# A change to a kernel

A Trainium2 kernel in raw Bass. Each change is traced through the code before it is run; then its result is given, and at the end why.

## The inputs

From the reference program:

~~~python
kernel_name = 'mk_conv_attn_hybrid_d4_conv_nchw256_r4_0a10c4'
~~~

The reference program's inputs, by name, type and shape:

~~~text
x: float32 [8, 64, 16, 16]
L0_conv_w_off: float32 [27, 64, 3, 3]
L0_conv_b_off: float32 [27]
L0_conv_w_dcn: float32 [64, 64, 3, 3]
L0_conv_b_dcn: float32 [64]
L1_conv_phi_w: float32 [24, 256]
L1_conv_phi_b: float32 [24]
L1_conv_rms_w: float32 [256]
L1_conv_alpha_pre: float32 [1]
L1_conv_alpha_post: float32 [1]
L1_conv_alpha_res: float32 [1]
L1_conv_conv_w: float32 [64, 64, 3, 3]
L1_conv_conv_b: float32 [64]
L2_attn_w_qkv: float32 [64, 1536]
L2_attn_w_proj: float32 [512, 64]
L2_attn_b_proj: float32 [64]
L2_ffn_Wg: float32 [64, 8]
L2_ffn_bg: float32 [8]
L2_ffn_W1: float32 [8, 64, 256]
L2_ffn_b1: float32 [8, 256]
L2_ffn_W2: float32 [8, 256, 64]
L2_ffn_b2: float32 [8, 64]
L3_attn_Wp: float32 [32, 64]
L3_attn_bp: float32 [32]
L3_attn_Wg: float32 [1, 32]
L3_ffn_gate_w: float32 [64, 16]
L3_ffn_gate_b: float32 [16]
L3_ffn_w1: float32 [16, 64, 128]
L3_ffn_w2: float32 [16, 64, 128]
L3_ffn_w3: float32 [16, 128, 64]
~~~

## The kernel

This version passes the check below. Parts that the changes do not touch are left out, as marked.

~~~python
from contextlib import ExitStack
import numpy as np
import concourse.bass as bass
from concourse import mybir
ALU = mybir.AluOpType
ACT = mybir.ActivationFunctionType
AX = mybir.AxisListType
F32 = mybir.dt.float32
F32R = mybir.dt.float32r
B, C, HH, WW = 8, 64, 16, 16
S = HH * WW
P = 128
J = B // 2
PT = S // P
NP = J * PT
NT = 2 * NP
TAPS = 9
NOFF = 3 * TAPS
PADW = WW + 2
STREAMS = 4
NPHI = 2 * STREAMS + STREAMS * STREAMS
SINKHORN = 20
HEADS = 8
HPAIRS = HEADS // 2
# ... lines 25 to 30 left out
EPS5 = 1e-5
def layout(*fields):
    at, where = 0, {}
    for name, width in fields:
# ... lines 35 to 37 left out
CONST, NCONST = layout(("ident", P), ("pair_mean", P), ("half_mean", P), ("base", PT * 2 * TAPS), ("grid", WW),
# ... lines 39 to 43 left out
WAT, NWAT = layout(("q", HPAIRS * 2 * C), ("k", HPAIRS * C), ("v", HPAIRS * 2 * C), ("p", HPAIRS * C))
W128, NW128 = layout(("b1", 2 * E2), ("w2_2", 2 * E2 * C), ("w3", E3 * C), ("b2", E2 // 2))
ROWS, NROWS = layout(("b_off", NOFF), ("b_proj", C), ("bg2", E2), ("bp", A3), ("wg", A3), ("bg3", E3),
                     ("phi_b", NPHI), ("alpha", 3))
CHUNK = 4
# ... lines 49 to 129 left out
def hybrid_kernel(nc, x, w64, wcv, wat, w128, wexp, rows, consts, out):
    with ExitStack() as ctx:
        def sem(name):
            return ctx.enter_context(nc.semaphore(name))
        def tensor(stack, name, *shape, dtype=F32):
            return stack.enter_context(nc.sbuf_tensor(name, [P, *shape], dtype))
        PS = ctx.enter_context(nc.psum_tensor("PS", [P, 8, 512], F32))
        def sb(name, *shape, dtype=F32):
            return tensor(ctx, name, *shape, dtype=dtype)
        cst = sb("cst", NCONST)
        wc = sb("wc", NW64)
        wk = sb("wk", NW128)
        rw = sb("rw", NROWS)
        score_arena = sb("score_arena", 9 * 384 + 774)
        w_off = score_arena[:, 2592:3078].rearrange("p (k n) -> p k n", k=TAPS)
        w_conv = score_arena[:, 3078:4230].rearrange("p (k n) -> p k n", k=TAPS)
        G2 = score_arena[:, 1296:2592].rearrange("p (j y x) -> p j y x", j=J, y=PADW)
        X = sb("X", J, S)
        X1 = sb("X1", J, S)
        stat = sb("stat", J, 6)
        mv = sb("mv", 2, J, 2)
        gmv = sb("gmv", J, 2)
        small = sb("small", 64)
        T = sb("T", NT, C)
        Y = sb("Y", NT, C)
# ... lines 155 to 160 stand in the diff
        sw = sb("sw", 2 * (E2 + A3 + E3), dtype=F32R)
        coord = sb("coord", NT, 2 * TAPS)
        mask = sb("mask", NT, TAPS)
        weff = sb("weff", NPHI)
        phr = sb("phr", STREAMS, NPHI)
        PB = sb("PB", B)
        cf = sb("cf", NPHI)
        M = sb("M", STREAMS, STREAMS)
        mn = sb("mn", STREAMS)
        V = sb("V", 3)
        V3 = sb("V3", J, 3)
# ... lines 172 to 183 left out
        with ExitStack() as early:
            hats_t = tensor(early, "hats", NT, 2 * TAPS, WW)
            U = tensor(early, "U", NT, TAPS * C)
            wa = tensor(early, "wa", NWAT)
# ... lines 188 to 194 left out
            with ExitStack() as first:
                G = tensor(first, "G", J, S)
                GHP = tensor(first, "GHP", J, PADW, PADW, dtype=F32R)
                GLP = tensor(first, "GLP", J, PADW, PADW, dtype=F32R)
                WO = tensor(first, "WO", TAPS, 4 * NOFF, dtype=F32R)
                OT = tensor(first, "OT", J, S)
# ... lines 201 to 207 stand in the diff
        pr8 = sb("pr8", CHUNK, E2 * C)
        stage = sb("stage", NEXP)
# ... lines 210 to 228 left out
        SW = {"wg2": (0, E2), "wp": (E2, A3), "wg3": (E2 + A3, E3)}
        SMALL64 = slice(W64["wg2"].start, W64["wg3"].stop)
        def w_(name, h=None):
            return wc[:, W64[name]] if h is None else wc[h * C:(h + 1) * C, W64[name]]
# ... lines 233 to 239 stand in the diff
        wat_loaded = sem("wat_loaded")
        w128_loaded = sem("w128_loaded")
        block_zeroed = sem("block_zeroed")
        off_block_loaded = sem("off_block_loaded")
# ... lines 244 to 250 left out
        var_ready = sem("var_ready")
        sd_ready = sem("sd_ready")
        norm_ready = sem("norm_ready")
        g_ready = sem("g_ready")
        ghp_ready = sem("ghp_ready")
        glp_ready = sem("glp_ready")
        wo_ready = sem("wo_ready")
# ... lines 258 to 261 left out
        table_loaded = sem("table_loaded")
# ... lines 263 to 286 left out
        logits_ready = sem("logits_ready")
        gates_ready = sem("gates_ready")
        v3_ready = sem("v3_ready")
        v3_diag_ready = sem("v3_diag_ready")
        cb_ready = sem("cb_ready")
        cb_copied = sem("cb_copied")
        scaled_conv_ready = sem("scaled_conv_ready")
        conv_added = sem("conv_added")
        conv_ready = sem("conv_ready")
        x2_ready = sem("x2_ready")
# ... lines 297 to 302 stand in the diff
        misc_free = sem("misc_free")
        side_filled = sem("side_filled")
        side_free = sem("side_free")
        lnvar_ready = sem("lnvar_ready")
        lninv_ready = sem("lninv_ready")
        y2_ready = sem("y2_ready")
        centered_ready = sem("centered_ready")
        qh_copied = sem("qh_copied")
# ... lines 311 to 339 left out
        TAP_STEPS = J * TAPS
        T_BANKS = (1, 2, 3, 4, 0, 7)
# ... lines 342 to 349 stand in the diff
                sp.dma_start(w_off[h * C:(h + 1) * C, :, h * NOFF:(h + 1) * NOFF],
                             wcv[:, WCV["w_off"]].rearrange("c (t o) -> c t o", t=TAPS)).then_inc(off_block_loaded, 16)
            for h in range(2):
                sp.dma_start(wc[h * C:(h + 1) * C, :], w64).then_inc(w64_loaded, 16)
            sp.wait_ge(block_zeroed, 2)
            for h in range(2):
                sp.dma_start(w_conv[h * C:(h + 1) * C, :, h * C:(h + 1) * C],
                             wcv[:, WCV["w_conv"]].rearrange("c (t o) -> c t o", t=TAPS)).then_inc(conv_block_loaded, 16)
            sp.dma_start(wa[:], wat).then_inc(wat_loaded, 16)
            sp.dma_start(wk[:], w128).then_inc(w128_loaded, 16)
            def store(c):
                sp.wait_ge(misc_free, FILL["oT", c] + 1)
                for h in range(2):
                    for pt in range(PT):
                        sp.dma_start(out[h * J + c, :, pt * P:(pt + 1) * P], X[pt * C:(pt + 1) * C, c, h * P:(h + 1) * P]).then_inc(stored, 16)
# ... lines 365 to 371 stand in the diff
                    sp.dma_start(stage[h * C:(h + 1) * C, :], wexp[m]).then_inc(stage_loaded, 16)
            sp.wait_ge(scores_ready, STEPS - HEADS)
            for u in range(UNITS2 + UNITS3):
                m, c, p = unit_of(u)
                if p == 0:
                    E = (E2, E3)[m]
                    sp.wait_ge(misc_free, FILL[("tB", "tD")[m], c] + 1)
                    sp.dma_start(gate_store[m, c, 0:E], gate_rows[0:E, c % 2]).then_inc(gate_stored, 16)
                    sp.wait_ge(gate_stored, 16 * (4 * m + c + 1))
                if u >= WIDE:
                    sp.wait_ge(combined, u - WIDE + 1)
                for i in range(2):
                    sp.dma_start(gate_wide[i * C:(i + 1) * C, u % WIDE, :],
                                 gate_store[m, c, 2 * p + i:2 * p + i + 1, :].to_broadcast([C, CW])).then_inc(gate_spread[u % WIDE], 16)
# ... lines 386 to 390 left out
        def _(pool):
            nc.gpsimd.memset(gs[:], 0.0).then_inc(gs_zeroed, 1)
            steps = [0]
            def step(ins):
                ins.then_inc(pool_step, 1)
                steps[0] += 1
            def settle():
                pool.wait_ge(pool_step, steps[0])
# ... lines 399 to 417 left out
            pool.wait_ge(gates_ready, 2)
            pool.wait_ge(table_loaded, 1)
# ... lines 420 to 425 left out
            step(nc.gpsimd.tensor_scalar(V[0:B, 2:3], gs[0:B, 1, 2:3], 0.5, None, ALU.mult))
            settle()
            step(nc.gpsimd.tensor_tensor(V[0:B, 1:2], gs[0:B, 0, 2:3], V[0:B, 2:3], ALU.mult))
            settle()
            nc.gpsimd.tensor_tensor(V3[0:B, :, 1:3], V[0:B, 1:3].unsqueeze(1).to_broadcast([B, J, 2]),
                                    cst[0:B, CONST["sel_image"]].unsqueeze(2).to_broadcast([B, J, 2]), ALU.mult).then_inc(v3_ready, 1)
# ... lines 432 to 440 stand in the diff
                cols = slice(4 * c, 4 * c + 4)
                nc.gpsimd.tensor_tensor(lnst[:, 2, cols], lnst[:, 1, cols], c_("neg_half"), ALU.pow).then_inc(lninv_ready, 1)
            def ln_scale(c):
                ln_power(c)
                pool.wait_ge(lninv_ready, norms[0])
                ts = slice(4 * c, 4 * c + 4)
                nc.gpsimd.tensor_tensor(Y[:, ts], Y[:, ts], lnst[:, 2, ts].unsqueeze(2).to_broadcast([P, CHUNK, C]), ALU.mult).then_inc(yn_ready, 1)
# ... lines 448 to 469 left out
            def add_unit(u):
# ... lines 471 to 476 left out
                nc.gpsimd.tensor_tensor(acc[:, c % 2], acc[:, c % 2], weighted[:, u % 2], ALU.add).then_inc(acc_added, 1)
                sums[0] += 1
            def split_stage(m):
                pool.wait_ge(stage_loaded, 32 * (m + 1))
                for at in range(0, NEXP, PIECE):
                    step(nc.gpsimd.tensor_copy(WH[:, m, at:at + PIECE], stage[:, at:at + PIECE]))
                settle()
                for at in range(0, NEXP, PIECE):
                    nc.gpsimd.tensor_tensor(WL[:, m, at:at + PIECE], stage[:, at:at + PIECE], WH[:, m, at:at + PIECE].bitcast(F32),
                                            ALU.subtract).then_inc(stage_split, 1)
            pool.wait_ge(rows_loaded, 16)
            def add_proj_bias(c, n):
# ... lines 489 to 498 stand in the diff
                    ln_power(c)
                if i == 1 and a >= 1:
                    pool.wait_ge(heads_normed, 2 * a)
                    settle()
                    fold(pr8[:, 2 * ((a - 1) % 2):2 * ((a - 1) % 2) + 2], HEADS * C, slice(2 * (a - 1), 2 * a))
# ... lines 504 to 530 left out
            for r in range(UNITS3):
# ... lines 532 to 544 left out
                if r == 17:
                    ln_scale(3)
                if r == 21:
# ... lines 548 to 565 stand in the diff
                if j == 0:
                    act.wait_ge(w64_loaded, 32)
# ... lines 568 to 573 stand in the diff
                act.wait_ge(offset_conv_ready, r + 1)
                nc.scalar.activation(OT[0:4 * NOFF, 2 * r:2 * r + 2, :].rearrange("p j n -> p (j n)"), PS[0:4 * NOFF, 5 + r, :],
                                     ACT.Copy).then_inc(ot_ready, 1)
            def u_copy(n):
                act.wait_ge(u_ready, n + 1)
                slot = 1 + 2 * (n % 3)
                nc.scalar.activation(U[:, n, :].rearrange("p (a n) -> p a n", a=2), PS[:, slot:slot + 2, 0:288],
                                     ACT.Copy).then_inc(u_copied, 1)
# ... lines 582 to 597 left out
            for i in range(TAP_STEPS):
                if i >= ST_TAPS:
                    act.wait_ge(tap_done, i - ST_TAPS + 1)
                for h in range(2):
                    m = 2 * i + h
                    act.wait_ge(st_ready, m + 1)
                    nc.scalar.activation(ST[:, i % ST_TAPS, h].rearrange("p t s -> p (t s)"), PS[:, T_BANKS[m % 6], :],
                                         ACT.Copy).then_inc(st_copied, 1)
                if i % TAPS in (2, 5) and i < TAP_STEPS - TAPS:
                    hat(i // TAPS + 1, i % TAPS // 5)
# ... lines 608 to 615 stand in the diff
            act.wait_ge(w64_loaded, 32)
            nc.scalar.activation(CB[:, :, 1:3], cbp, ACT.Copy).then_inc(cb_copied, 1)
            nc.scalar.activation(bb[:], cbp[:, :, 1], ACT.Copy, scale=w_("conv_b")).then_inc(cb_copied, 1)
            act.wait_ge(cb_copied, 2)
            for j in range(J):
                act.wait_ge(conv_ready, j // 2 + 1)
# ... lines 622 to 630 stand in the diff
                    act.wait_ge(side_filled, SIDE[name] + 1)
                else:
                    act.wait_ge(misc_filled, FILL[name] + 1)
                bank = PS[:, 2 if on_side(name) else 7, :]
                if kind == "q":
                    nc.scalar.activation(QH[:, a % 2, 2 * i:2 * i + 2, :].rearrange("p g n -> p (g n)"), bank, ACT.Copy).then_inc(qh_copied, 1)
                else:
                    nc.scalar.activation(VV[:, a % 2, i, :], bank, ACT.Copy).then_inc(side_free if on_side(name) else misc_free, 1)
            def copy_probs(v):
                act.wait_ge(pT_ready, v + 1)
# ... lines 641 to 646 stand in the diff
                if s < STEPS:
                    a, g = divmod(s, HEADS)
# ... lines 649 to 653 left out
                    for qt in range(PT):
                        cols = slice(0, P) if qt == 0 else slice(P, 3 * P)
                        ins = nc.scalar.activation(PR[:, s % 3, cols], MS[:, s % 3, cols], ACT.Exp, bias=nmx[:, s % 3, qt:qt + 1],
                                                   scale=-1.0, accum_out=rsum[:, a % 2, qt, g:g + 1])
# ... lines 658 to 669 left out
            def y_high(c, twice):
                scaled[0] += 1
                act.wait_ge(yn_ready, scaled[0])
                ts = slice(4 * c, 4 * c + 4)
# ... lines 674 to 685 left out
            def copy_rows(name, c):
# ... lines 687 to 689 left out
                E = E2 if name == "tB" else E3
                act.wait_ge(misc_filled, FILL[name, c] + 1)
                nc.scalar.activation(gate_rows[0:E, c % 2], PS[0:E, 7, :], ACT.Copy).then_inc(misc_free, 1)
            for n in range(4 * UNITS2):
# ... lines 694 to 698 left out
                nc.scalar.activation(hid[:, n % 4], PS[:, HID_BANKS[n % 4], :], ACT.Gelu,
                                     bias=wk[:, W128["b1"]][:, r:r + 1]).then_inc(gelu_done, 1)
# ... lines 701 to 727 left out
        def _(dve):
            steps = [0]
            def step(ins):
                ins.then_inc(dve_step, 1)
# ... lines 732 to 759 stand in the diff
            def apply_norm(n, src, dst):
# ... lines 761 to 770 stand in the diff
                dve.wait_ge(ghp_ready, j + 1)
# ... lines 772 to 782 stand in the diff
            step(nc.vector.tensor_tensor(phr[:], w_("phi").rearrange("p (n o) -> p n o", n=STREAMS),
                                         w_("rms").unsqueeze(2).to_broadcast([P, STREAMS, NPHI]), ALU.mult))
            step(nc.vector.tensor_tensor(c_("base").rearrange("p (a k) -> p a k", a=PT), c_("base").rearrange("p (a k) -> p a k", a=PT),
                                         rw[:, ROWS["b_off"]][:, 0:2 * TAPS].unsqueeze(1).to_broadcast([P, PT, 2 * TAPS]), ALU.add))
            settle()
            step(nc.vector.tensor_reduce(weff[:], phr[:].rearrange("p n o -> p o n"), AX.X, ALU.add))
# ... lines 789 to 808 left out
            def hat_diff(j):
                nc.vector.tensor_tensor(chunk(j), coord[:, 4 * j:4 * j + 4].rearrange("p t k -> p (t k)").unsqueeze(2).to_broadcast([P, 8 * TAPS, WW]),
                                        c_("grid").unsqueeze(1).to_broadcast([P, 8 * TAPS, WW]), ALU.subtract).then_inc(hat_diff_ready, 1)
# ... lines 812 to 814 left out
            def x1_image(j):
                dve.wait_ge(tap_done, TAPS * (j + 1))
# ... lines 817 to 823 stand in the diff
                hx = chunk(j).rearrange("p (k c) q -> p c k q", c=2)[:, 1]
                step(nc.vector.tensor_tensor(hx, hx, mask[:, 4 * j:4 * j + 4].rearrange("p t k -> p (t k)").unsqueeze(2).to_broadcast([P, 4 * TAPS, WW]),
                                             ALU.mult))
# ... lines 827 to 829 left out
                for t in range(TAPS // TRIPLE):
# ... lines 831 to 833 left out
                    for b in range(2 * PT):
                        hk = hats[:, 4 * j + b].rearrange("p (k c) q -> p c k q", c=2)[:, :, TRIPLE * t:TRIPLE * (t + 1)]
                        nc.vector.tensor_tensor(prods[unit % 2][:, b].rearrange("p k (a b) -> p k a b", a=HH),
                                                hk[:, 0].unsqueeze(3).to_broadcast([P, TRIPLE, HH, WW]),
                                                hk[:, 1].unsqueeze(2).to_broadcast([P, TRIPLE, HH, WW]), ALU.mult).then_inc(prod_ready, 1)
# ... lines 839 to 843 left out
                    if t == 1 and j >= 1:
                        x1_image(j - 1)
# ... lines 846 to 856 stand in the diff
            step(nc.vector.reciprocal(small[:, 24:24 + J], small[:, 8:8 + J]))
            settle()
            dve.wait_ge(pads_zeroed, 4)
            for h in range(2):
                hs = slice(h * C, (h + 1) * C)
                nc.vector.tensor_tensor(PB[hs, h * J:(h + 1) * J], pooled[hs], small[hs, 24:24 + J], ALU.mult).then_inc(pb_ready, 1)
# ... lines 863 to 888 stand in the diff
            def second_residual(j):
                dve.wait_ge(conv_added, j + 1)
                nc.vector.scalar_tensor_tensor(img(X1)[:, j], G2[:, j, 1:HH + 1, 1:WW + 1], CB[:, j, 0:1],
                                               img(X1)[:, j], ALU.mult, ALU.add).then_inc(x2_ready, 1)
# ... lines 893 to 898 left out
            norms = [0]
            def ln_center(c):
                ts = slice(4 * c, 4 * c + 4)
# ... lines 902 to 904 left out
                nc.vector.scalar_tensor_tensor(Y[:, ts], lnst[:, 0, ts].unsqueeze(2).to_broadcast([P, CHUNK, C]), -1.0 / C, T[:, ts],
                                               ALU.mult, ALU.add).then_inc(centered_ready, 1)
            def ln_variance(c):
                ts = slice(4 * c, 4 * c + 4)
                norms[0] += 1
                dve.wait_ge(centered_ready, norms[0])
                step(nc.vector.tensor_tensor(Y2[:, ts, 0:C], Y[:, ts], Y[:, ts], ALU.mult))
                settle()
                step(nc.vector.tensor_reduce(lnst[:, 1, ts], Y2[:, ts, 0:C], AX.X, ALU.add))
                settle()
                nc.vector.tensor_scalar(lnst[:, 1, ts], lnst[:, 1, ts], 1.0 / C, EPS5, ALU.mult, ALU.add).then_inc(lnvar_ready, 1)
            def ln_stats(c):
                ln_center(c)
                ln_variance(c)
            outs, lows = [0], [0]
# ... lines 920 to 925 stand in the diff
                step(nc.vector.tensor_copy(Y2[:, ts, 0:C].bitcast(F32R), Y[:, ts]))
                if twice:
                    step(nc.vector.tensor_copy(Y2[:, ts, 2 * C:3 * C].bitcast(F32R), Y[:, ts]))
                settle()
                nc.vector.tensor_tensor(Y2[:, ts, C:2 * C], Y[:, ts], Y2[:, ts, 0:C], ALU.subtract).then_inc(y2_ready, 1)
            def ln_low(c):
                ts = slice(4 * c, 4 * c + 4)
# ... lines 933 to 935 left out
                nc.vector.tensor_tensor(Y2[:, ts, C:2 * C], Y[:, ts], Y2[:, ts, 0:C], ALU.subtract).then_inc(y2_ready, 1)
            def ln_evac(name, c):
                dve.wait_ge(misc_filled, FILL[name, c] + 1)
                nc.vector.tensor_copy((YX if name[0] == "z" else YTs)[:, c * CW:(c + 1) * CW], PS[:, 7, :]).then_inc(misc_free, 1)
# ... lines 940 to 948 stand in the diff
                _, a, i = name
                queries[0] += 1
# ... lines 951 to 955 left out
                nc.vector.tensor_tensor(QL[:, a % 2, 2 * i:2 * i + 2, :].rearrange("p g n -> p (g n)"), PS[:, 2 if on_side(name) else 7, :],
                                        QH[:, a % 2, 2 * i:2 * i + 2, :].rearrange("p g n -> p (g n)").bitcast(F32),
                                        ALU.subtract).then_inc(side_free if on_side(name) else misc_free, 1)
            def normalise(a, hq):
                hh = slice(4 * hq, 4 * hq + 4)
                dve.wait_ge(probs_ready, HEADS * a + 4 * hq + 4)
# ... lines 962 to 970 left out
            def take_logits(name, c, bias, E):
                lg = tg[:, 0, 0:CHUNK * E].rearrange("p (t e) -> p t e", e=E)
                bank = PS[:, 7, 0:2 * CHUNK * E].rearrange("p (t r e) -> p r t e", r=2, e=E)
# ... lines 974 to 981 left out
            def first_max(src, m, hot, E):
                _, key, _, _, _, _, _, mk, _ = top_views(E)
# ... lines 984 to 993 left out
            def top_first(name, c, E):
                lg, _, h1, _, _, m1, _, _, _ = top_views(E)
                dve.wait_ge(misc_free, FILL[name, c] + 1)
                first_max(lg, m1, h1, E)
            def top_second(E):
                lg, _, h1, l2, df, m1, m2, _, _ = top_views(E)
# ... lines 1000 to 1002 left out
                nc.vector.tensor_tensor(df, m2, m1, ALU.subtract).then_inc(top_diff_ready, 1)
            def top_gate(c, E):
                _, _, h1, l2, _, _, _, mk, w1 = top_views(E)
# ... lines 1006 to 1010 left out
                step(nc.vector.reciprocal(w1, w1))
                settle()
                step(nc.vector.tensor_tensor(mk, ex, w1, ALU.mult))
                settle()
                step(nc.vector.tensor_tensor(h1, h1, wide(w1, E), ALU.mult))
                step(nc.vector.tensor_tensor(l2, l2, wide(mk, E), ALU.mult))
# ... lines 1017 to 1025 stand in the diff
                    if what[0] == "q":
                        query_remainders(what)
                    elif what[0] in ("yA", "yB", "zB"):
# ... lines 1029 to 1033 left out
            for s in range(STEPS):
# ... lines 1035 to 1038 left out
                nc.vector.tensor_tensor_reduce(MS[:, s % 3, 0:P], PS[:, s % 2, 0:P], c_("causal")[:, P:2 * P], -SCALE, 1e30,
                                               ALU.add, ALU.min, nmx[:, s % 3, 0:1])
                nc.vector.tensor_tensor_reduce(MS[:, s % 3, P:3 * P], PS[:, s % 2, P:3 * P], c_("causal"), -SCALE, 1e30,
                                               ALU.add, ALU.min, nmx[:, s % 3, 1:2]).then_inc(masked_ready, 1)
                if s >= 1:
                    take_fills(s - 1)
                if g == 3 and a >= 1:
                    normalise(a - 1, 1)
                if g == 7:
                    normalise(a, 0)
                if s in (2, 17, 25):
                    ln_center({2: 1, 17: 2, 25: 3}[s])
                if s in (3, 18, 26):
                    ln_variance({3: 1, 18: 2, 26: 3}[s])
                if s in (5, 20, 30):
                    ln_out({5: 1, 20: 2, 30: 3}[s], False)
# ... lines 1055 to 1068 left out
            def combine(u):
# ... lines 1070 to 1078 left out
                to = weighted[:, u % 2] if p else acc[:, c % 2]
# ... lines 1080 to 1096 left out
            def window_bias(c):
                dve.wait_ge(misc_filled, FILL["pC", c] + 1)
                bank = PS[:, 7, 0:2 * CHUNK * A3].rearrange("p (t r a) -> p r t a", r=2, a=A3)
# ... lines 1100 to 1116 left out
            def window_add(c):
                bank = PS[:, 7, 0:CHUNK * (C + 1)].rearrange("p (t c) -> p t c", c=C + 1)
# ... lines 1119 to 1244 left out
        def _(pe):
            mm = nc.tensor.matmul
            def keep_awake(bank, times, width):
                for _ in range(times):
                    mm(PS[:, bank, 0:width], ident, cst[:, 0:width], start=True, stop=True)
# ... lines 1250 to 1270 left out
            for ip in range(NP):
                j, pt = divmod(ip, PT)
                for h in range(2):
# ... lines 1274 to 1279 left out
                    hs = slice(h * C, (h + 1) * C)
# ... lines 1281 to 1320 left out
            mm(PS[:, 3, 0:J], c_("half_mean"), small[:, 20:20 + J], start=True, stop=True).then_inc(q_ready, 1)
            pe.wait_ge(conv_block_loaded, 32)
            def conv(r):
                pe.wait_ge(g_ready, J + 2 * r + 2)
# ... lines 1325 to 1330 left out
            mm(PS[0:B, 3, 0:NPHI], PB[:], weff[:], start=True, stop=True).then_inc(coef_ready, 1)
            conv(0)
            pe.wait_ge(v3_ready, 1)
            spread = cst[0:B, CONST["sel_half"]]
# ... lines 1335 to 1353 stand in the diff
            def take(*name):
                assert FILLS[fills[0]] == name, (FILLS[fills[0]], name)
# ... lines 1356 to 1362 stand in the diff
                take("xT", j)
                for pt in range(PT):
                    ins = nc.tensor.transpose(PS[:, 7, pt * P:(pt + 1) * P], X1[:, j, pt * P:(pt + 1) * P], ident)
                ins.then_inc(misc_filled, 1)
            yts = [0]
            def transpose_y(name, c):
                at = C if name[0] == "z" else 0
# ... lines 1370 to 1375 left out
            def project(name):
# ... lines 1377 to 1381 left out
                bank = 2 if on_side(name) else 7
# ... lines 1383 to 1391 left out
            def small_projection(name, c, weight, width):
                take(name, c)
                at, n = SW[weight][0], 2 * width
# ... lines 1395 to 1420 left out
            def result(c):
                pe.wait_ge(misc_free, FILL["fE", c] + 1)
                take("oT", c)
                for h in range(2):
                    t = 4 * c + 2 * h
                    ins = nc.tensor.transpose(PS[:, 7, h * P:(h + 1) * P], T[:, t:t + 2, :].rearrange("p t c -> p (t c)"), ident)
                ins.then_inc(misc_filled, 1)
# ... lines 1428 to 1434 stand in the diff
            transpose_x(1)
            def wait_projection(name):
# ... lines 1437 to 1514 left out
            def split_pair(banks, m, tiles, c):
                cs = slice(c * CW, (c + 1) * CW)
                for k, (w, ys) in enumerate(((WH, (YTs, YX)), (WL, (YTs, YX)), (WH, (YX, YTs)))):
                    for i in range(2):
                        hs = slice(i * C, (i + 1) * C)
# ... lines 1520 to 1623 left out
~~~

## The check

Each version is built for the chip and then run in the instruction-level simulator with its race detector on. The run must end, and the outputs must be finite and agree with the reference within bounds. A version can fail by a data race, a semaphore race, a deadlock, NaN or inf, wrong values, a read of memory that it has not written, or a refusal by the build. The simulator fills memory that was never written with NaN and refuses most reads of bytes that still belong to an earlier tile. The race detector takes semaphore waits and drains, with what follows from them, as order. Queue order serves between TensorE's matmuls and transposes, except in the row-tile case below; on another engine it does not order a compute instruction's write after an earlier compute instruction's read, whatever the distance. It also counts as data races, when nothing orders them, two engines on one PSUM bank and 32-partition quadrant, reads included; two matmuls from different row tiles of one tiling mode into one bank and quadrant; and two Pool instructions in which different Q7 cores both read or both write the same 16 partitions, the cores being counted from each operand's start partition. A wait on an engine's compute instruction covers its earlier compute instructions. Most reads of SBUF or PSUM bytes last written under another tensor's name are refused, padding included.

## Change 1, to the kernel above

~~~diff
--- before.py
+++ after.py
@@ -155,6 +155,7 @@
         Y2 = sb("Y2", NT, 3 * C)
         YTs = sb("YTs", NT * P, dtype=F32R)
         YX = sb("YX", NT * P, dtype=F32R)
+        minus = YX[:, 0:P]
         lnst = sb("lnst", 3, NT)
         AVH = sb("AVH", 3 * 512, dtype=F32R)
         AVL = sb("AVL", 3 * 512, dtype=F32R)
@@ -201,7 +202,6 @@
             prods = [tensor(early, f"prod{n}", PT * 2, TRIPLE, S) for n in range(2)]
         hats = hats_t[:]
         HC = U[:, 0:2].rearrange("p a b -> p (a b)")[:, 0:J * S].rearrange("p (j s) -> p j s", j=J)
-        av = prods[0][:].rearrange("p b k q -> p (b k q)")[:, 0:3 * 512]
         QH = sb("QH", 2, HEADS, S, dtype=F32R)
         QL = sb("QL", 2, HEADS, S, dtype=F32R)
         VV = sb("VV", 2, PT, HEADS * C)
@@ -233,7 +233,7 @@
         ident = c_("ident")
         def img(t):
             return t[:].rearrange("p j (y x) -> p j y x", y=HH)
-        x_loaded = sem("x_loaded")
+        x_loaded = [sem(f"x_loaded{j}") for j in range(J)]
         const_loaded = sem("const_loaded")
         rows_loaded = sem("rows_loaded")
         w64_loaded = sem("w64_loaded")
@@ -297,6 +297,9 @@
         av_ready = sem("av_ready")
         avh_ready = sem("avh_ready")
         avl_ready = sem("avl_ready")
+        av_taken = sem("av_taken")
+        minus_ready = sem("minus_ready")
+        ln_sd_ready = sem("ln_sd_ready")
         stage_loaded = sem("stage_loaded")
         stage_split = sem("stage_split")
         misc_filled = sem("misc_filled")
@@ -342,8 +345,8 @@
         block = ctx.enter_context(nc.Block())
         @block.sync
         def _(sp):
-            for h in range(2):
-                sp.dma_start(X[h * C:(h + 1) * C], x[h * J:(h + 1) * J].rearrange("j c s -> c j s")).then_inc(x_loaded, 16)
+            for j in range(J):
+                sp.dma_start(X[0:C, j], x[j]).then_inc(x_loaded[j], 16)
             sp.dma_start(cst[:], consts).then_inc(const_loaded, 16)
             sp.wait_ge(block_zeroed, 1)
             for h in range(2):
@@ -365,7 +368,7 @@
             for m in range(3):
                 if m == 0:
                     sp.wait_ge(x1_tile_ready, J)
-                    sp.wait_ge(avl_ready, 1)
+                    sp.wait_ge(avl_ready, 2)
                 else:
                     sp.wait_ge(stage_split, m * (NEXP // PIECE))
                 for h in range(2):
@@ -432,9 +435,7 @@
             for j in range(J):
                 pool.wait_ge(scaled_conv_ready, j + 1)
                 nc.gpsimd.tensor_tensor(X1[:, j], X1[:, j], HC[:, j], ALU.add).then_inc(conv_added, 1)
-            pool.wait_ge(avh_ready, 4)
-            nc.gpsimd.tensor_tensor(AVL[:], av, AVH[:].bitcast(F32), ALU.subtract).then_inc(avl_ready, 1)
-            norms = [0]
+            norms = [1]
             def ln_power(c):
                 norms[0] += 1
                 pool.wait_ge(lnvar_ready, norms[0])
@@ -489,10 +490,10 @@
                 pool.wait_ge(centered_ready, n)
                 tt = T[:, 4 * c:4 * c + 4, :]
                 step(nc.gpsimd.tensor_tensor(tt, tt, rw[:, ROWS["b_proj"]].unsqueeze(1).to_broadcast([P, CHUNK, C]), ALU.add))
-            ln_power(0)
-            add_proj_bias(0, 1)
             for s in range(STEPS + 2):
                 a, i = divmod(s, HEADS)
+                if s == 1:
+                    add_proj_bias(0, 1)
                 if s in (3, 17, 25):
                     c = {3: 1, 17: 2, 25: 3}[s]
                     add_proj_bias(c, {1: 2, 2: 3, 3: 5}[c])
@@ -548,18 +549,20 @@
                     top_power()
         @block.scalar
         def _(act):
+            for j in range(J):
+                act.dma_start(X[C:2 * C, j], x[J + j]).then_inc(x_loaded[j], 16)
             act.dma_start(rw[:], rows.to_broadcast([P, NROWS])).then_inc(rows_loaded, 16)
             def sqrt(n, ap):
                 act.wait_ge(var_ready, n)
                 nc.scalar.activation(ap, ap, ACT.Sqrt).then_inc(sd_ready, 1)
+            act.wait_ge(off_block_loaded, 32)
+            nc.scalar.activation(WO[:, :, 0:2 * NOFF], w_off, ACT.Copy).then_inc(wo_ready, 1)
             sqrt(1, small[:, 0:J])
             act.wait_ge(pads_zeroed, 1)
+            act.wait_ge(norm_ready, 1)
             for j in range(J):
-                act.wait_ge(g_ready, j + 1)
-                nc.scalar.activation(GHP[:, j, 1:HH + 1, 1:WW + 1], img(G)[:, j], ACT.Copy).then_inc(ghp_ready, 1)
-                if j == 0:
-                    act.wait_ge(off_block_loaded, 32)
-                    nc.scalar.activation(WO[:, :, 0:2 * NOFF], w_off, ACT.Copy).then_inc(wo_ready, 1)
+                nc.scalar.activation(GHP[:, j, 1:HH + 1, 1:WW + 1], img(X)[:, j], ACT.Identity, bias=small[:, 12 + j:13 + j],
+                                     scale=small[:, 4 + j:5 + j]).then_inc(ghp_ready, 1)
             for j in range(J):
                 act.wait_ge(g_ready, j + 1)
                 nc.scalar.activation(GH[:, j], G[:, j], ACT.Copy).then_inc(gh_ready, 1)
@@ -568,6 +571,8 @@
                     nc.scalar.activation(DH[:], w_("w_dcn"), ACT.Copy).then_inc(dh_ready, 1)
             for at, width in SW.values():
                 nc.scalar.activation(sw[:, 2 * at:2 * at + width], wc[:, SMALL64][:, at:at + width], ACT.Copy).then_inc(swh_ready, 1)
+            act.wait_ge(const_loaded, 16)
+            nc.scalar.activation(minus, ident, ACT.Copy, scale=-1.0).then_inc(minus_ready, 1)
             act.wait_ge(gs_zeroed, 1)
             nc.scalar.activation(gs[:, 0], gs[:, 0], ACT.Sigmoid).then_inc(table_loaded, 1)
             for r in range(2):
@@ -608,8 +613,11 @@
             sqrt(2, small[:, 0:J])
             act.wait_ge(qe_ready, 1)
             nc.scalar.activation(small[:, 8:8 + J], small[:, 8:8 + J], ACT.Sqrt).then_inc(qs_ready, 1)
+            act.wait_ge(logits_ready, 1)
+            act.wait_ge(rows_loaded, 16)
+            nc.scalar.activation(M[0:B].rearrange("p a b -> p (a b)"), cf[0:B, 2 * STREAMS:NPHI], ACT.Exp,
+                                 scale=rw[0:B, ROWS["alpha"]][:, 2:3]).then_inc(gates_ready, 1)
             act.wait_ge(logits_ready, 3)
-            nc.scalar.activation(M[0:B].rearrange("p a b -> p (a b)"), cf[0:B, 2 * STREAMS:NPHI], ACT.Exp).then_inc(gates_ready, 1)
             nc.scalar.activation(cf[0:B, 0:2 * STREAMS], cf[0:B, 0:2 * STREAMS], ACT.Sigmoid).then_inc(gates_ready, 1)
             act.wait_ge(cb_ready, 1)
             cbp = PS[:, 3, 32:32 + 2 * J].rearrange("p (j k) -> p j k", k=2)
@@ -622,9 +630,17 @@
                 nc.scalar.activation(HC[:, j], PS[:, 1 + j // 2, (j % 2) * S:(j % 2 + 1) * S], ACT.Identity, bias=bb[:, j:j + 1],
                                      scale=CB[:, j, 1:2]).then_inc(scaled_conv_ready, 1)
             act.wait_ge(av_ready, 1)
-            for to in (AVH[:], av):
-                nc.scalar.activation(to[:, 0:1024].rearrange("p (a n) -> p a n", a=2), PS[:, 4:6, :], ACT.Copy).then_inc(avh_ready, 1)
-                nc.scalar.activation(to[:, 1024:1536].rearrange("p (a n) -> p a n", a=2), PS[:, 6:8, 0:256], ACT.Copy).then_inc(avh_ready, 1)
+            def copy_av(to, ready):
+                nc.scalar.activation(to[:, 0:1024].rearrange("p (a n) -> p a n", a=2), PS[:, 4:6, :], ACT.Copy).then_inc(ready, 1)
+                nc.scalar.activation(to[:, 1024:1536].rearrange("p (a n) -> p a n", a=2), PS[:, 6:8, 0:256], ACT.Copy).then_inc(ready, 1)
+            copy_av(AVH, avh_ready)
+            act.wait_ge(av_taken, 1)
+            copy_av(AVL, avl_ready)
+            nc.scalar.activation(small[:, 40:40 + J], small[:, 8:8 + J], ACT.Sqrt).then_inc(table_loaded, 1)
+            act.wait_ge(lnvar_ready, 1)
+            nc.scalar.activation(lnst[:, 1, 0:4], lnst[:, 1, 0:4], ACT.Sqrt).then_inc(ln_sd_ready, 1)
+            act.wait_ge(table_loaded, 2)
+            nc.scalar.activation(small[:, 44:44 + J], small[:, 40:40 + J], ACT.Exp).then_inc(table_loaded, 1)
             def project(name):
                 kind, a, i = name
                 if on_side(name):
@@ -641,6 +657,7 @@
                 if v >= 3:
                     act.wait_ge(pv_done, v - 2)
                 nc.scalar.activation(PTs[:, v % 3, :], PS[:, 3 + v % 2, 0:384], ACT.Copy).then_inc(pT_copied, 1)
+            act.wait_ge(conv_added, J)
             for name in FIRST_PROJECTIONS:
                 project(name)
             for s in range(STEPS + 1):
@@ -732,28 +749,34 @@
                 steps[0] += 1
             def settle():
                 dve.wait_ge(dve_step, steps[0])
-            def image_stats(src, j):
+            def image_stats(n, src, j):
                 step(nc.vector.bn_stats(stat[:, j, :], src[:, j, :]))
+                settle()
+                step(nc.vector.bn_aggr(mv[:, n, j, :], stat[:, j, :]))
             def group_norm(n):
-                settle()
-                for j in range(J):
-                    step(nc.vector.bn_aggr(mv[:, n, j, :], stat[:, j, :]))
                 settle()
                 mean, var = mv[:, n, :, 0], mv[:, n, :, 1]
                 step(nc.vector.tensor_tensor(small[:, 0:J], mean, mean, ALU.mult))
                 settle()
                 nc.vector.tensor_tensor(var, var, small[:, 0:J], ALU.add).then_inc(moments_ready, 1)
+                if n == 0:
+                    dve.wait_ge(wo_ready, 1)
+                    dve.wait_ge(off_block_loaded, 32)
+                    nc.vector.tensor_tensor(WO[:, :, 2 * NOFF:4 * NOFF], w_off, WO[:, :, 0:2 * NOFF].bitcast(F32),
+                                            ALU.subtract).then_inc(wo_ready, 1)
                 dve.wait_ge(group_moments_ready, n + 1)
                 step(nc.vector.tensor_copy(gmv[:].rearrange("p j m -> p (j m)"), PS[:, 7, 0:2 * J]))
                 settle()
                 step(nc.vector.tensor_tensor(small[:, 4:4 + J], gmv[:, :, 0], gmv[:, :, 0], ALU.mult))
                 settle()
-                step(nc.vector.tensor_tensor(small[:, 0:J], gmv[:, :, 1], small[:, 4:4 + J], ALU.subtract))
-                settle()
-                nc.vector.tensor_scalar(small[:, 0:J], small[:, 0:J], EPS5, None, ALU.add).then_inc(var_ready, 1)
+                nc.vector.scalar_tensor_tensor(small[:, 0:J], gmv[:, :, 1], EPS5, small[:, 4:4 + J], ALU.add,
+                                               ALU.subtract).then_inc(var_ready, 1)
+                if n == 1:
+                    step(nc.vector.tensor_tensor(small[:, 16:16 + J], mv[:, 1, :, 0], gmv[:, :, 0], ALU.subtract))
                 dve.wait_ge(sd_ready, n + 1)
                 step(nc.vector.reciprocal(small[:, 4:4 + J], small[:, 0:J]))
                 settle()
+            def norm_bias(n):
                 nc.vector.scalar_tensor_tensor(small[:, 12:12 + J], gmv[:, :, 0], -1.0, small[:, 4:4 + J], ALU.mult,
                                                ALU.mult).then_inc(norm_ready, 1)
                 dve.wait_ge(norm_ready, n + 1)
@@ -761,10 +784,11 @@
                 for j in range(J):
                     nc.vector.tensor_scalar(dst[:, j], img(src)[:, j], small[:, 4 + j:5 + j],
                                             small[:, 12 + j:13 + j], ALU.mult, ALU.add).then_inc(g_ready, 1)
-            dve.wait_ge(x_loaded, 32)
             for j in range(J):
-                image_stats(X, j)
+                dve.wait_ge(x_loaded[j], 32)
+                image_stats(0, X, j)
             group_norm(0)
+            norm_bias(0)
             apply_norm(0, X, img(G))
             dve.wait_ge(pads_zeroed, 2)
             for j in range(J):
@@ -772,11 +796,6 @@
                 dve.wait_ge(g_ready, j + 1)
                 nc.vector.tensor_tensor(GLP[:, j, 1:HH + 1, 1:WW + 1], img(G)[:, j], GHP[:, j, 1:HH + 1, 1:WW + 1].bitcast(F32),
                                         ALU.subtract).then_inc(glp_ready, 1)
-                if j == 0:
-                    dve.wait_ge(wo_ready, 1)
-                    dve.wait_ge(off_block_loaded, 32)
-                    nc.vector.tensor_tensor(WO[:, :, 2 * NOFF:4 * NOFF], w_off, WO[:, :, 0:2 * NOFF].bitcast(F32),
-                                            ALU.subtract).then_inc(wo_ready, 1)
             dve.wait_ge(w64_loaded, 32)
             dve.wait_ge(rows_loaded, 16)
             dve.wait_ge(const_loaded, 16)
@@ -817,7 +836,7 @@
                 nc.vector.scalar_tensor_tensor(X1[:, j], PS[:, 5 + j % 2, 0:S], w_("b_dcn"), X[:, j],
                                                ALU.add, ALU.add).then_inc(x1_tile_ready, 1)
                 dve.wait_ge(x1_tile_ready, j + 1)
-                image_stats(X1, j)
+                image_stats(1, X1, j)
             for j in range(J):
                 dve.wait_ge(hat_ready, j + 1)
                 dve.wait_ge(mask_ready, 1)
@@ -846,11 +865,10 @@
             x1_image(J - 1)
             group_norm(1)
             pooled = small[:, 16:16 + J]
-            step(nc.vector.tensor_tensor(pooled, mv[:, 1, :, 0], gmv[:, :, 0], ALU.subtract))
-            settle()
             step(nc.vector.tensor_tensor(pooled, pooled, small[:, 4:4 + J], ALU.mult))
             settle()
             nc.vector.tensor_tensor(small[:, 20:20 + J], pooled, pooled, ALU.mult).then_inc(sq_ready, 1)
+            norm_bias(1)
             dve.wait_ge(q_ready, 1)
             nc.vector.tensor_scalar(small[:, 8:8 + J], PS[:, 3, 0:J], 1e-20, None, ALU.add).then_inc(qe_ready, 1)
             dve.wait_ge(qs_ready, 1)
@@ -863,26 +881,26 @@
             dve.wait_ge(pads_zeroed, 3)
             apply_norm(1, X1, G2[:, :, 1:HH + 1, 1:WW + 1])
             dve.wait_ge(coef_ready, 1)
-            step(nc.vector.tensor_tensor(cf[0:B], PS[0:B, 3, 0:NPHI], rw[0:B, ROWS["phi_b"]], ALU.add))
-            settle()
+            nc.vector.tensor_tensor(cf[0:B], PS[0:B, 3, 0:NPHI], rw[0:B, ROWS["phi_b"]], ALU.add).then_inc(logits_ready, 1)
+            dve.wait_ge(logits_ready, 1)
             al = rw[0:B, ROWS["alpha"]]
             nc.vector.tensor_scalar(cf[0:B, 0:4], cf[0:B, 0:4], al[:, 0:1], None, ALU.mult).then_inc(logits_ready, 1)
             nc.vector.tensor_scalar(cf[0:B, 4:8], cf[0:B, 4:8], al[:, 1:2], None, ALU.mult).then_inc(logits_ready, 1)
-            nc.vector.tensor_scalar(cf[0:B, 8:NPHI], cf[0:B, 8:NPHI], al[:, 2:3], None, ALU.mult).then_inc(logits_ready, 1)
             dve.wait_ge(gates_ready, 1)
             MM = M[0:B]
-            for _ in range(SINKHORN):
+            diag = MM.rearrange("p a b -> p (a b)")[:, 0:16:5]
+            for n in range(SINKHORN):
                 for view in (MM, MM.rearrange("p a b -> p b a")):
                     step(nc.vector.tensor_reduce(mn[0:B], view, AX.X, ALU.add))
                     settle()
                     step(nc.vector.reciprocal(mn[0:B], mn[0:B]))
                     settle()
-                    step(nc.vector.tensor_tensor(view, view, mn[0:B].unsqueeze(2).to_broadcast([B, STREAMS, STREAMS]), ALU.mult))
-                    settle()
-            step(nc.vector.tensor_reduce(V[0:B, 0:1], MM.rearrange("p a b -> p (a b)")[:, 0:16:5], AX.X, ALU.add))
+                    if n < SINKHORN - 1 or view is MM:
+                        step(nc.vector.tensor_tensor(view, view, mn[0:B].unsqueeze(2).to_broadcast([B, STREAMS, STREAMS]), ALU.mult))
+                        settle()
+            step(nc.vector.tensor_tensor_reduce(diag, diag, mn[0:B], 1.0 / STREAMS, 0.0, ALU.mult, ALU.add, V[0:B, 0:1]))
             settle()
-            nc.vector.scalar_tensor_tensor(V3[0:B, :, 0], V[0:B, 0:1].to_broadcast([B, J]), 1.0 / STREAMS,
-                                           cst[0:B, CONST["sel_image"]], ALU.mult, ALU.mult).then_inc(v3_diag_ready, 1)
+            nc.vector.tensor_scalar(V3[0:B, :, 0], cst[0:B, CONST["sel_image"]], V[0:B, 0:1], None, ALU.mult).then_inc(v3_diag_ready, 1)
             dve.wait_ge(cb_ready, 2)
             step(nc.vector.tensor_copy(CB[:, :, 0], PS[:, 0, 0:J]))
             settle()
@@ -920,6 +938,9 @@
             def ln_out(c, twice):
                 ts = slice(4 * c, 4 * c + 4)
                 outs[0] += 1
+                if outs[0] == 1:
+                    dve.wait_ge(ln_sd_ready, 1)
+                    nc.vector.reciprocal(lnst[:, 2, ts], lnst[:, 1, ts]).then_inc(lninv_ready, 1)
                 dve.wait_ge(lninv_ready, outs[0])
                 step(nc.vector.tensor_tensor(Y[:, ts], Y[:, ts], lnst[:, 2, ts].unsqueeze(2).to_broadcast([P, CHUNK, C]), ALU.mult))
                 settle()
@@ -940,9 +961,8 @@
             second_residual(0)
             take_tokens(0)
             ln_stats(0)
-            for j in range(1, J):
-                second_residual(j)
             ln_out(0, False)
+            second_residual(1)
             ln_evac("yA", 0)
             queries = [0]
             def query_remainders(name):
@@ -1017,9 +1037,12 @@
                 settle()
                 nc.vector.tensor_tensor(gate[:, 0 if E == E2 else 1, 4 * c:4 * c + 4, 0:E], h1, l2, ALU.add).then_inc(gate_ready, 1)
                 dve.wait_ge(gate_ready, tops[0])
+            dve.wait_ge(conv_added, J)
             for name in FIRST_PROJECTIONS:
                 if name[0] == "q":
                     query_remainders(name)
+            second_residual(2)
+            second_residual(3)
             take_tokens(1)
             def take_fills(s):
                 for what in attention_fills(s):
@@ -1335,19 +1358,28 @@
             mm(PS[:, 3, 32:32 + 2 * J].rearrange("p (j k) -> p j k", k=2), spread, V3[0:B, :, 1:3], start=True, stop=True).then_inc(cb_ready, 1)
             conv(1)
             pe.wait_ge(wat_loaded, 16)
-            for g in range(HEADS):
-                odd, hp = divmod(g, HPAIRS)
-                hs = slice(odd * C, (odd + 1) * C)
-                mm(PS[:, 4 + odd, hp * P:(hp + 1) * P], wa[hs, WAT["q"]][:, hp * P:(hp + 1) * P],
-                   wa[hs, WAT["k"]][:, hp * C:(hp + 1) * C].unsqueeze(1).to_broadcast([C, 2, C]), start=True, stop=True)
-            for g in range(HEADS):
-                odd, hp = divmod(g, HPAIRS)
-                hs = slice(odd * C, (odd + 1) * C)
-                ins = mm(PS[:, 6 + odd, hp * C:(hp + 1) * C], wa[hs, WAT["v"]][:, hp * P:(hp + 1) * P],
-                         wa[hs, WAT["p"]][:, hp * C:(hp + 1) * C], start=True, stop=True)
-            ins.then_inc(av_ready, 1)
+            def attention_weights(again):
+                for g in range(HEADS):
+                    odd, hp = divmod(g, HPAIRS)
+                    hs = slice(odd * C, (odd + 1) * C)
+                    mm(PS[:, 4 + odd, hp * P:(hp + 1) * P], wa[hs, WAT["q"]][:, hp * P:(hp + 1) * P],
+                       wa[hs, WAT["k"]][:, hp * C:(hp + 1) * C].unsqueeze(1).to_broadcast([C, 2, C]), start=not again or hp == 0, stop=not again)
+                for g in range(HEADS):
+                    odd, hp = divmod(g, HPAIRS)
+                    hs = slice(odd * C, (odd + 1) * C)
+                    ins = mm(PS[:, 6 + odd, hp * C:(hp + 1) * C], wa[hs, WAT["v"]][:, hp * P:(hp + 1) * P],
+                             wa[hs, WAT["p"]][:, hp * C:(hp + 1) * C], start=not again or hp == 0, stop=not again)
+                return ins
+            attention_weights(False).then_inc(av_ready, 1)
+            pe.wait_ge(minus_ready, 1)
+            pe.wait_ge(avh_ready, 2)
+            attention_weights(True)
+            for n, (bank, width) in enumerate(((4, 512), (5, 512), (6, 256), (7, 256))):
+                at = 512 * n if n < 2 else 1024 + 256 * (n - 2)
+                ins = mm(PS[:, bank, 0:width], minus, AVH[:, at:at + width], start=False, stop=True)
+            ins.then_inc(av_taken, 1)
             pe.wait_ge(scaled_conv_ready, J)
-            keep_awake(2, 8, 4 * P)
+            keep_awake(2, 3, 4 * P)
             pe.wait_ge(v3_diag_ready, 1)
             mm(PS[:, 0, 0:J], spread, V3[0:B, :, 0], start=True, stop=True).then_inc(cb_ready, 1)
             fills = [0]
@@ -1356,7 +1388,7 @@
                 if fills[0]:
                     pe.wait_ge(misc_free, fills[0])
                 else:
-                    pe.wait_ge(avh_ready, 4)
+                    pe.wait_ge(avl_ready, 2)
                 fills[0] += 1
             def transpose_x(j):
                 pe.wait_ge(x2_ready, j + 1)
@@ -1428,7 +1460,7 @@
             transpose_x(0)
             keep_awake(2, 5, 4 * P)
             transpose_y("yA", 0)
-            pe.wait_ge(avl_ready, 1)
+            pe.wait_ge(avl_ready, 2)
             pe.wait_ge(misc_free, FILL["yA", 0] + 1)
             for name in FIRST_PROJECTIONS:
                 project(name)
~~~

### Trace

1. Hunks in order.
- `minus = YX[:, 0:P]`, a name for 128 F32R columns. `av` (a view in `prods[0]`) goes.
- `x_loaded` becomes J semaphores. New: `av_taken`, `minus_ready`, `ln_sd_ready`.
- SP loads `X[0:C, j]` and ACT loads `X[C:2*C, j]`. The SP stage wait becomes `avl_ready` 2.
- Pool loses the AVL subtraction, `norms` starts at 1, `ln_power(0)` goes, and `add_proj_bias(0, 1)` moves to s == 1.
- ACT: WO first, GHP straight from X, `minus`, Exp with scale, `copy_av` twice, table warmers on small 40:48, Sqrt of `lnst[:, 1, 0:4]`, a `conv_added` wait.
- DVE: aggregation per image, WO low part inside `group_norm(0)`, fused variance, `norm_bias` split off, shorter Sinkhorn tail, reciprocal in the first `ln_out`, residuals 2 and 3 later.
- PE: attention weights twice in banks 4 to 7, then `minus` times AVH. The first `take` waits `avl_ready` 2.

2. Loads. Each `x_loaded[j]` gets 16 from SP and 16 from ACT, and DVE waits 32, the whole total, so no partial mix meets it. `x[j]` is [64, 256], as the old `"j c s -> c j s"` implies. ACT's GHP reads all of X after `norm_ready` 1, which DVE raises after all four waits.

3. Does WO moving to the front of ACT make a cycle? ACT waits `off_block_loaded` 32, SP waits `block_zeroed` 1, whose producer is left out. DVE waits `wo_ready` 1 after `moments_ready`. ACT reaches `sqrt(1, ...)` only after WO, and WO needs nothing from DVE in the printed lines. The DVE increment makes 2 and follows its own wait for 1. No cycle is visible.

4. GHP operands. `small[4:8]` is written by a reciprocal and settled, `small[12:16]` carries `norm_ready`. Group norm 1 rewrites both, and DVE has by then waited `ghp_ready` 4. ACT's rounding may differ from DVE's G, but GLP is G minus the actual GHP, so the sum stands.

5. Group norm. `bn_stats`, settle, `bn_aggr` writes `mv[:, n, j]`, and `group_norm` settles before reading. The fused form gives (E2 + eps) - mean². Its read of `small[4:8]` precedes the reciprocal's write through `var_ready` and `sd_ready`. For n = 1, the step writing `small[16:20]` is counted before the settle that follows the reciprocal, so the multiplication by `small[4:8]` sees it. `norm_bias(1)` writes 12:16, last read by `apply_norm(0)`, which the `g_ready` 4 wait covers.

6. Gates. The add raises `logits_ready` to 1, and ACT's Exp reads `cf` 8:24 while DVE scales 0:4 and 4:8, disjoint bytes. Sigmoid waits 3. The scale is a [B, 1] operand, legal for ACTIVATE, and ACT waits `rows_loaded`.
Sinkhorn: for n = 19 the first view is `MM` itself and is multiplied. The second leaves mn[b] = 1 / column sum. The diagonal 0, 5, 10, 15 times mn gives M[i,i]·mn[i]. The attention use of the same instruction shows scaled output and reduction, so V is a quarter of the sum. It is settled, then `V3[..., 0]` is formed. Values agree.

7. Second weights pass. Are the partial sums right? In bank 4, g = 0 has start=True, clearing the bank's bits and writing 0:128. g = 1 to 3 find clear bits and overwrite, as the Trainium skill's PSUM page describes. g = 4 to 7 do the same in bank 5. Banks 6 and 7 get four blocks of 64 columns, 256 in all. Then `minus` adds over 512, 512, 256, 256, with AVH offsets 0, 512, 1024, 1280, matching the copies. All bits are set there, so it accumulates A - AVH. Row tiles: odd 0 uses banks 4 and 6, odd 1 uses 5 and 7, so no two 64-row tiles meet in a bank. The K = 128 matmuls are another tiling mode.

8. Order around banks 4 to 7. PE waits `avh_ready` 2 before overwriting what ACT read. ACT waits `av_taken` before reading. The first bank 7 fill waits `avl_ready` 2. `av_taken` sits on the last matmul and covers the earlier ones.

9. `minus`: ACT writes it after `const_loaded`, in F32R under YX's own name, and PE waits `minus_ready`. The first later writer is `ln_evac` for z names, after a `misc_filled` that PE raises past those reads. It closes.

10. Removed Pool subtraction: what did `avl_ready` from Pool cover? It also followed Pool's reads of HC. Offsets in the early region, in floats: hats 16·18·16 = 4608; HC lies at 4608 to 5632. QH takes 0 to 4096, QL 4096 to 8192, VV 8192 to 10240, then pr8 and stage. QL overlaps HC, and DVE now has `dve.wait_ge(conv_added, J)` before it. ACT has the same wait. Stage lies above 10240, clear of HC; over `wa` the SP wait on `avl_ready` 2 implies PE's second reading ended. Other Pool reads in omitted lines cannot be judged.

11. Layer norm. DVE raises `lnvar_ready` to 1, ACT takes the root in place, DVE waits `ln_sd_ready`, inverts, raises `lninv_ready` to 1 and waits it. Pool's first call has norms 2 and waits `lnvar_ready` 2, raised in `ln_variance(1)` at s = 3, after DVE's wait. Two engines increment `lninv_ready`, but in forced order.
The chain before is PE `take` (avl 2), `x2_ready` 1, tokens, statistics. ACT has finished both copies by then. No cycle.

12. Warmers. `small[8:12]` was written by ACT; DVE waited `qs_ready` and raised logits that ACT waited on. Exp waits `table_loaded` 2. Outputs go to 40:48, inside 64; other users of those columns are not printed.

13. Late residuals. `second_residual(2)` and `(3)` read G2 in `score_arena` 1944:2592. ACT's later arena writes follow `masked_ready`, on a DVE instruction after them. DVE's own MS writes at s = 0 have no printed wait covering the read. Would they overlap? The placement of MS is left out; nine slots of 384 with MS first put slot 0 at 0:384, clear of G2. The printed lines show no overlap. `x2_ready` still counts 1 to 4 in order, and PE's FIRST_PROJECTIONS precede `transpose_x(1)`, so no cycle.

14. Bias move. Pool adds the projection bias to T chunk 0 at s = 1 behind `centered_ready` 1, and the fold at s = 9 comes after a settle.

15. Weighing: no fault is established. The riskiest new accesses are the QL and QH writes over HC, closed by the two `conv_added` waits, and the reuse of banks 4 to 7, closed by `avh_ready` 2, `av_taken` and `avl_ready` 2. The leftover doubt is arena placement in omitted lines. The version is expected to pass.

Verdict before the run: it passes the check (chance of passing: 76 in 100).

### Result

The version passed the check.

## Why change 1 passed

A near version failed with a data race:

~~~text
RaceCondition: Single-core race (core 0)
WRITE(QL) without proper synchronization with prior op READ(U) which is Pool instruction #28, but this WRITE is only synchronized with Pool instructions through #27.
Prior Instruction I-308 :  PL TensorTensor wait:S[scaled_conv_ready]>=3 out=[dt.float32@X1_set+512:[[1024, 128], [1, 256]]] in=[dt.float32@X1_set+512:[[1024, 128], [1, 256]], dt.float32@U_set+512:[[9216, 128], [1, 256]]] op=AluOpType.add  update:S[conv_added]++1
[cut]
~~~

From that version to this one:

~~~diff
--- before.py
+++ after.py
@@ -658,4 +658,5 @@
                     act.wait_ge(pv_done, v - 2)
                 nc.scalar.activation(PTs[:, v % 3, :], PS[:, 3 + v % 2, 0:384], ACT.Copy).then_inc(pT_copied, 1)
+            act.wait_ge(conv_added, J)
             for name in FIRST_PROJECTIONS:
                 project(name)
@@ -1037,7 +1038,10 @@
                 nc.vector.tensor_tensor(gate[:, 0 if E == E2 else 1, 4 * c:4 * c + 4, 0:E], h1, l2, ALU.add).then_inc(gate_ready, 1)
                 dve.wait_ge(gate_ready, tops[0])
+            dve.wait_ge(conv_added, J)
             for name in FIRST_PROJECTIONS:
                 if name[0] == "q":
                     query_remainders(name)
+            second_residual(2)
+            second_residual(3)
             take_tokens(1)
             def take_fills(s):
@@ -1066,6 +1070,4 @@
                 if g == 7:
                     normalise(a, 0)
-                if s in (1, 4):
-                    second_residual(2 + s // 4)
                 if s in (2, 17, 25):
                     ln_center({2: 1, 17: 2, 25: 3}[s])
@@ -1378,5 +1380,5 @@
             ins.then_inc(av_taken, 1)
             pe.wait_ge(scaled_conv_ready, J)
-            keep_awake(2, 8, 4 * P)
+            keep_awake(2, 3, 4 * P)
             pe.wait_ge(v3_diag_ready, 1)
             mm(PS[:, 0, 0:J], spread, V3[0:B, :, 0], start=True, stop=True).then_inc(cb_ready, 1)
~~~

The easiest place to break is the reuse of `U`. `HC` is a view of `U`, and `QL` later takes the same bytes. By the printed shapes `HC` holds floats 4608 to 5632 of the early region, and `QL` holds 4096 to 8192. Pool reads `HC[:, j]` in the four adds that raise `conv_added`. Before the change, DVE ran `second_residual` for all images before `query_remainders`, so it had waited for `conv_added` 4. The new order leaves only residuals 0 and 1 there. `dve.wait_ge(conv_added, J)` restores the count before the first `QL` write.

The near version lacked that wait and ran residuals 2 and 3 inside the step loop. Its message names WRITE(QL) against READ(U), Pool #28. I-308 waits `scaled_conv_ready` 3 and reads `U_set+512`, which is image 2. Synchronisation reached only #27, the image 1 add that `second_residual(1)` had waited for. This fits the lines that differ.

The deciding rule is the check's: a write by another engine needs a semaphore path from the earlier read. The Trainium skill agrees that engines synchronise only through semaphores. Change 1 also removed the Pool subtraction, whose `avl_ready` came after all four adds. A simulator pass does not prove the chip run.

The trace in hindsight. The forecast was right. Step 10 decided it: it found `QL` over `HC` and the DVE wait on `conv_added`.

Step 15 is false in "QL and QH writes over HC": step 10's own numbers end `QH` at 4096, while `HC` starts at 4608, so only `QL` overlaps. The need for ACT's `act.wait_ge(conv_added, J)` is therefore not shown by `QH`; no run isolates it.

Step 5 is false in "last read by `apply_norm(0)`": ACT's GHP activations also read `small[12:16]` as bias, and the `ghp_ready` waits up to 4 cover them.

Step 13 guessed where `MS` lies, step 12 lacked the other users of columns 40:48, and steps 3 and 10 met omitted Pool lines. The pass settles these doubts for the simulator only.

To carry over. When a change removes or delays instructions whose waits also covered another engine's reads of reused memory, list the tensors that take those bytes and check that each writer still waits for the last read, here `conv_added` 4 rather than 2.
